# A change to a kernel

A Trainium2 kernel in raw Bass. Each change is traced through the code before it is run; then its result is given, and at the end why.

## The kernel

This version passes the check below. Parts that the changes do not touch are left out, as marked.

~~~python
import math
from contextlib import ExitStack
import concourse.bass as bass
from concourse import mybir
ALU = mybir.AluOpType
ACT = mybir.ActivationFunctionType
AX = mybir.AxisListType
F32 = mybir.dt.float32
F16 = mybir.dt.float16
F32R = mybir.dt.float32r
BF16 = mybir.dt.bfloat16
I32 = mybir.dt.int32
RMAX = bass.bass_isa.ReduceOp.max
P = 128
B, C, HW = 4, 64, 16
NB = HW * HW
M = B * NB
T = M // P
HALF = M // 2
# ... lines 20 to 23 left out
HEADS, NEXP, HID = 4, 4, 128
# ... lines 25 to 28 left out
LAST = M - 1
KEY0 = M * M
# ... lines 31 to 36 left out
BINS = 32
# ... lines 38 to 45 left out
LOTS = ((0, 4), (4, 7), (7, 8))
BIG = 1e30
WS, AH, AD = 16, 8, 8
KEYS, AG, QUADS = 32, 4, 4
VW = AG * AD + AG
# ... lines 51 to 56 stand in the diff
           ("same_quad", P, P), ("sel_hist", P, BINS), ("steps", P, STEPS), ("node", P, T)]
PARTS_B = [("w_attn", C, C), ("triu", C, C), ("w_gat", C, GD),
# ... lines 59 to 65 stand in the diff
def columns(parts):
    at, out = 0, {}
    for name, rows, n in parts:
        out[name] = (rows, at, n)
        at += n
    return out
def build(nc, x, edges, wa, wb, wc, wd, out):
    with ExitStack() as ctx:
        def sb(name, shape, dt=F32):
            return ctx.enter_context(nc.sbuf_tensor(name, shape, dt))
        made = {}
        def S(name):
            if name not in made:
                made[name] = ctx.enter_context(nc.semaphore(name))
            return made[name]
        WA, WB = (sb(n, [P, width(p)]) for n, p in (("WA", PARTS_A), ("WB", PARTS_B)))
        shared = sb("shared", [P, 2 * EC])
        EI = shared[:, :].bitcast(I32).rearrange("p (r c) -> p r c", r=2)
        WC = shared[:, 0:width(PARTS_C)]
        def places(*tensors):
            with ExitStack() as lot:
                return [lot.enter_context(nc.sbuf_tensor(name, [P, n], dt)) for name, n, dt in tensors]
        (FW12r,) = places(("FW12r", 2 * 2 * FE * HID, F32R))
        FW12 = FW12r[:, :].rearrange("p (k n) -> p k n", k=2)
        CT = sb("CT", [P, T, M])
        CTw = CT[:, :, :].rearrange("p i m -> p (i m)")
        (FW3r,) = places(("FW3r", 2 * FE * C, F32R))
# ... lines 93 to 96 left out
        for t, p in ((WA, PARTS_A), (WB, PARTS_B), (WC, PARTS_C)):
            for name, (rows, at, n) in columns(p).items():
                place[name] = t[0:rows, at:at + n]
        def W(name):
            return place[name]
        ident = W("ident")
        ps = ctx.enter_context(nc.psum_tensor("ps", [P, 8, 512], F32))
        X0 = sb("X0", [C + 1, M])
        x1 = sb("x1", [C, M])
        tok = sb("tok", [P, T, C])
        nrm = sb("nrm", [P, T, C])
        centred = sb("centred", [P, T, C])
        nrmT = sb("nrmT", [C + 1, M])
        vT = nrm
        _, FH, NR, NH, _, WQr, _, GT = places(("pad_f", 3584, F32), ("FHr", 4096, F32R), ("N4r", M, F32R), ("N4h", M, F32R),
                               ("pad_g", 1024, F32), ("WQr", 2 * QKV, F32R), ("pad_h", 4096 - 2 * QKV, F32), ("GTr", M, F32R))
        big = sb("big", [P, 96 * 256], F32)
        at = CT[:, 3:5, :].rearrange("p a n -> p (a n)").rearrange("p (i m) -> p i m", i=T)
        atT = CT[:, 5:7, :].rearrange("p a n -> p (a n)").rearrange("p (b u n) -> p b u n", b=B, u=2)
        small = sb("small", [P, 1024])
        ones = sb("ones", [P, P])
        mean64 = sb("mean64", [C, C])
        halfneg = sb("halfneg", [P, T])
        iota_h = sb("iota_h", [P, M], F16)
        zeros_h = sb("zeros_h", [P, 512], BF16)
        iota_i = CT[:, 0, :].bitcast(I32)
        def of_shared(a, n, dt=F32):
            return shared[:, a:a + n].bitcast(dt) if dt != F32 else shared[:, a:a + n]
        compi, srcc, dig, dlo = (of_shared(k * CC, CC, I32) for k in range(4))
# ... lines 126 to 132 stand in the diff
            return big[0:rows, a:a + n]
        def onehot_hist():
            n = BINS * HCH // 2
            return [CTw[:, k * n:(k + 1) * n].bitcast(BF16).rearrange("p (g q) -> p g q", q=4 * BINS) for k in range(2)]
        def same_dst(k, s):
            at0 = sum(SLOTS - 1 - j for j in range(k)) * P
            return part(0, SLOTS * M // 2).bitcast(BF16)[:, at0:at0 + (SLOTS - 1 - k) * P], (s - k - 1) * P
        def src_turned():
            return part(0, SLOTS * M // 2).bitcast(BF16).rearrange("p (b n) -> p b n", b=T)
        def src_hot():
            return part(0, SLOTS * M // 2).bitcast(BF16).rearrange("p (s m) -> p s m", s=SLOTS)
        def dst_hot():
            return part(SLOTS * M // 2, SLOTS * M // 2).bitcast(BF16).rearrange("p (s m) -> p s m", s=SLOTS)
        def edge_row(k):
            return part(SLOTS * M + (1 - k) * SLOTS * P // 2, SLOTS * P // 2).bitcast(F16)
        def same_dst_slot():
            return part(18432, SLOTS * P // 2).bitcast(BF16)
        def rank_wide():
            return part(17408, SLOTS * RANKS * SPLIT // 2).bitcast(BF16).rearrange("p (s n) -> p s n", s=SLOTS)
        def state():
            return part(20480, SLOTS * STATE // 2).bitcast(BF16).rearrange("p (s n) -> p s n", s=SLOTS)
        def logits():
            return part(23616, T * ENTRIES * HEADS)
        def weights():
            return part(23616 + T * ENTRIES * HEADS, T * ENTRIES * HEADS)
# ... lines 158 to 177 left out
        def q3():
            return part(0, 2 * M).rearrange("p (a n) -> p a n", a=2)
        def k3():
            return part(2 * M, 2 * M).rearrange("p (a n) -> p a n", a=2)
        def vx():
            return part(12288, T * QUADS * 2 * VW).rearrange("p (n a c) -> p n a c", n=T * QUADS, a=2)
        def wbias():
            return part(4672, KEYS)
        def near():
            return part(16896, T * AH * KEYS).rearrange("p (i a g k) -> p i a g k", i=T, a=2, g=AG)
        def pT():
            return part(14848, T * AH * KEYS).rearrange("p (i a q) -> p i a q", i=T, a=2)
        def scores_psum(r):
            b = 4 * (r in (1, 2))
            return ps[:, b:b + 4, 0:2 * 2 * KEYS]
# ... lines 193 to 196 left out
        def nrm2():
            return part(8704, T * P).rearrange("p (i c) -> p i c", i=T)
        def fsil(n):
            return part((n % 3) * 512, 512)
        def fhid(n):
            return part(1536 + (n % 4) * 512, 512)
        def fhid_r(n, k):
            return FH[:, (2 * (n % 4) + k) * 512:(2 * (n % 4) + k + 1) * 512]
# ... lines 205 to 211 stand in the diff
            return NR[:, :]
        def tokens_hi():
            return NH[:, :]
        def fw12_raw():
            return CTw[:, 2 * FE * HID:4 * FE * HID]
        def fw3_raw():
            return part(19968, FE * C)
        def fw_part(k):
            if k == 2:
                three = fw3_raw().rearrange("p (e n) -> p e n", e=FE)
                return three, FW3[:, :, 0, :], FW3[:, :, 1, :]
            c = slice((k - (k > 2)) * M, (k - (k > 2) + 1) * M)
            return fw12_raw()[:, c], FW12[:, 0, c], FW12[:, 1, c]
        def fdiff():
            return part(23040, P)
        def fexp():
            return part(23168, P)
        def gt(a, n):
            return gtmp[:, a:a + n]
        def gat_d():
            return gt(312, 8)
        def gat_e():
            return gt(320, 8)
        def cut(a, n, rows=P):
            return small[0:rows, a:a + n]
        nmax, ssum, rsum = cut(0, 8), cut(8, 8), cut(16, 8)
        st6, mv = cut(24, 48), cut(72, 16)
        vareps, rstd = cut(88, 8), cut(96, 8)
# ... lines 240 to 257 left out
        nothing = cut(836, T * RANKS)
# ... lines 259 to 290 left out
            def link(ins):
                count[0] += 1
                ins.then_inc(S(name), 1)
                eng.wait_ge(S(name), count[0])
                return ins
            return link
        def bank(b, n=512, rows=P):
            return ps[0:rows, b, 0:n]
        def bank2(b, rows=P):
            return ps[0:rows, b:b + 2, :].rearrange("p a n -> p (a n)")
# ... lines 301 to 304 left out
        def _(sp):
# ... lines 306 to 315 left out
            sp.dma_start(fw12_raw(), wd[:, 0:2 * FE * HID]).then_inc(S("wd_in"), 16)
            sp.dma_start(fw3_raw(), wd[:, 2 * FE * HID:]).then_inc(S("wd_in"), 16)
            sp.wait_ge(S("out_ready"), 2)
            sp.dma_start(out.rearrange("b c n -> c b n"), x1[:, :].rearrange("c (b n) -> c b n", b=B)).then_inc(S("out_done"), 16)
            sp.wait_ge(S("out_done"), 16)
        @block.gpsimd
        def _(pool):
# ... lines 323 to 333 left out
            def inv_sqrt(n, rows, cols):
                pool.wait_ge(S("vareps"), n)
                nc.gpsimd.tensor_tensor(rstd[0:rows, 0:cols], vareps[0:rows, 0:cols], halfneg[0:rows, 0:cols],
                                        ALU.pow).then_inc(S("rstd"), 1)
# ... lines 338 to 344 left out
            with pool.If(more > 0):
                pool.wait_ge(S("keys_counted"), 1)
                nc.gpsimd.partition_all_reduce(restall, rest, P, RMAX).then_inc(S("left_max"), 1)
                for n in range(HEADS * T):
                    pool.wait_ge(S("general_logits"), n + 1)
                    nc.gpsimd.tensor_tensor(general_row(6), euler.to_broadcast([P, M]), general_row(5),
# ... lines 351 to 353 left out
            pool.wait_ge(S("nrm2"), 1)
            nc.gpsimd.memset(vx(), 0.0).then_inc(S("vx"), 1)
            pool.wait_ge(S("vx"), 1)
            for g in range(AG):
                last = nc.gpsimd.memset(vx()[32 * g:32 * g + 32, :, :, AG * AD + g], 1.0)
# ... lines 359 to 364 stand in the diff
            for n in range(2 * FE):
                pool.wait_ge(S("fhid_hi"), n + 1)
                if n >= 4:
                    pool.wait_ge(S("f_psum"), n - 3)
                rest_of(fhid_r(n, 1), fhid(n), fhid_r(n, 0)).then_inc(S("fhid_lo"), 1)
        MORE_STEPS = 2 * ROUNDS + 3
        @block.tensor
        def _(pe):
            mm = nc.tensor.matmul
            def expert_hidden(pe, mm, e):
# ... lines 375 to 378 left out
                for h in range(2):
                    last = mm(bank(6 * (e % 2) + h), W("w1")[:, e * HID:(e + 1) * HID],
                              nrmT[0:C, h * HALF:(h + 1) * HALF], start=True, stop=True)
                last.then_inc(S("hid_psum"), 1)
            def expert_out(pe, mm, e):
                pe.wait_ge(S("gathered"), e + 1)
                pe.wait_ge(S("hid"), e + 1)
                mm(bank(e), ones[0:1, :], W("b2")[:, e * C:(e + 1) * C].unsqueeze(1).to_broadcast([1, T, C]),
                   start=True, stop=False)
                for i in range(T):
                    last = mm(ps[:, e, i * C:(i + 1) * C], hid(e)[:, i * P:(i + 1) * P],
                              W("w2")[:, e * C:(e + 1) * C], start=False, stop=i == T - 1)
                last.then_inc(S("expert_psum"), 1)
            def keep_warm(mm, n, b=7):
                for _ in range(n):
                    mm(bank(b), zeros_h[:, 0:P], zeros_h[:, 0:512], start=True, stop=True)
# ... lines 395 to 478 left out
            mm(ps[0:C, 4, 0:B], mean64[:, :], mv[0:C, 0:2 * B:2], start=True, stop=True).then_inc(S("gn_mean"), 1)
# ... lines 480 to 572 left out
            with pe.If(more > 0):
# ... lines 574 to 576 left out
                with pe.Fori(0, further) as r:
                    pe.wait_ge(S("more_onehot"), r + 1)
                    for n in range(2 * T):
                        pe.wait_ge(S("more_sb"), r * (2 * T) + (n if n >= 2 else 1))
                        for s in range(SLOTS):
                            last = mm(bank(6 + n % 2), dst_hot()[:, s, (n // 2) * P:(n // 2 + 1) * P],
                                      src_hot()[:, s, (n % 2) * HALF:(n % 2 + 1) * HALF], start=s == 0, stop=s == SLOTS - 1)
                        last.then_inc(S("more_psum"), 1)
                pe.wait_ge(S("more_sb"), further * (2 * T) + 1)
                for n in range(HEADS * (1 + NEXP)):
# ... lines 587 to 589 left out
                    for b in range(T):
                        c = b * 2 * HEADS + h if k == 0 else b * GD + h * NEXP + k - 1
                        column = (asd if k == 0 else h_sb)[:, c:c + 1]
                        last = mm(ps[:, 2 * (n % 2) + b // 4, (b % 4) * P:(b % 4 + 1) * P], column.to_broadcast([P, P]), ident,
                                  start=True, stop=True)
                    last.then_inc(S("general_row_psum"), 1)
            def transpose_twice(n):
                pe.wait_ge(S("nrm2"), n)
                for i in range(T):
                    last = nc.tensor.transpose(ps[:, i // 4, (i % 4) * P:(i % 4 + 1) * P], nrm2()[:, i, :], ident)
                last.then_inc(S("twice_psum"), 1)
            pe.wait_ge(S("t3"), 1)
# ... lines 602 to 608 stand in the diff
                    for a in range(2):
                        for l in range(2):
                            c = l * QKV + (2 * k + a) * P
                            last = mm(bank(4 * h + 2 * k + a), WQr[:, c:c + P], tokens_r()[:, h * HALF:(h + 1) * HALF],
                                      start=l == 0, stop=l == 1)
                    last.then_inc(S("k3_psum" if k else "q3_psum"), 1)
            def window_scores(pe, mm, r):
                for q in range(4):
                    i, a = 2 * r + q // 2, q % 2
                    for u in range(QUADS):
                        n = i * P + 32 * u
                        for g in range(AG):
                            last = mm(scores_psum(r)[32 * u:32 * u + 32, g, q * KEYS:(q + 1) * KEYS],
                                      q3()[32 * g:32 * g + 32, a, n:n + KEYS], k3()[32 * g:32 * g + 32, a, n:n + KEYS],
                                      start=True, stop=True)
                last.then_inc(S("s_psum"), 1)
            def window_turn(pe, r):
                pe.wait_ge(S("below_max"), r + 1)
                for q in range(4):
                    last = nc.tensor.transpose(ps[:, 4 + r, q * P:(q + 1) * P],
                                               near()[:, 2 * r + q // 2, q % 2].rearrange("p g k -> p (g k)"), ident)
# ... lines 630 to 646 left out
            for i in range(T):
                for l in range(2):
                    c = l * QKV + 4 * P
                    last = mm(ps[:, 0, i * C:(i + 1) * C], tokens_r()[:, i * P:(i + 1) * P], WQr[:, c:c + C], start=l == 0,
# ... lines 651 to 664 left out
            for h in range(2):
                pe.wait_ge(S("o3_sb"), h + 1)
                for i in range(4 * h, 4 * h + 4):
                    last = nc.tensor.transpose(ps[0:C, 2 + h, (i % 4) * P:(i % 4 + 1) * P], nrm[:, i, :], ident)
                last.then_inc(S("o3T_psum"), 1)
            for h in range(2):
                pe.wait_ge(S("o3T_sb"), h + 1)
                for i in range(4 * h, 4 * h + 4):
# ... lines 673 to 688 stand in the diff
                    pe.wait_ge(S("fw_lo"), (1, 2, 4, 5)[e // 4])
                if n >= 2:
                    pe.wait_ge(S("fhid_u"), n - 1)
                for k in range(2):
                    for l in range(2):
                        c = (2 * e + k) * HID
# ... lines 695 to 709 stand in the diff
            for n in range(2 * FE):
                if n >= 2:
                    f_hidden(pe, mm, n)
                if n == 4:
                    pe.wait_ge(S("fw_lo"), 3)
# ... lines 715 to 718 left out
                mm(bank(3 * (n % 2) + 2), selr[:, n // 2:n // 2 + 1].to_broadcast([P, P]),
                   GT[:, (n % 2) * HALF:(n % 2 + 1) * HALF], start=True, stop=True).then_inc(S("gate_rows"), 1)
            for n in range(2 * FE - 4, 2 * FE):
                f_out(pe, mm, n)
            for h in range(2):
                pe.wait_ge(S("facc_1" if h else "facc_0"), 1)
                mm(bank(h, rows=C), W("fold"), facc()[:, h * HALF:(h + 1) * HALF], start=True,
                   stop=True).then_inc(S("fold_psum"), 1)
        @block.scalar
        def _(act):
# ... lines 729 to 739 left out
            def edge_row_out(act, n):
                act.wait_ge(S("edge_rows"), n + 1)
                c = (n % 4) * 4 * P
                nc.scalar.copy(edge_row(n // 4)[:, c:c + 4 * P], bank(6 + n % 2)).then_inc(S("edge_rows_sb"), 1)
# ... lines 744 to 748 left out
            def found_out(act, half):
                act.wait_ge(S("found_psum"), half + 1)
                n = SLOTS // 2 * SPLIT
                nc.scalar.copy(h_found()[:, half * n:(half + 1) * n], ps[:, 3 + half, 0:n]).then_inc(S("found"), 1)
# ... lines 753 to 756 left out
            def expert_gelu(act, e):
                act.wait_ge(S("hid_psum"), e + 1)
                fn(hid(e), bank2(6 * (e % 2)), ACT.Gelu, bias=W("b1")[:, e:e + 1]).then_inc(S("hid"), 1)
            act.wait_ge(S("qk_psum"), 1)
            nc.scalar.copy(qs[:, :], bank2(0, C8)).then_inc(S("q_sb"), 1)
            act.wait_ge(S("v_psum"), 1)
            nc.scalar.copy(vT[:, :, :].rearrange("p i c -> p (i c)"), bank(4)).then_inc(S("v_sb"), 1)
# ... lines 764 to 767 left out
            for b in (1, 3):
                act.wait_ge(S("attnT"), b + 1)
                act.wait_ge(S("attnT_sb"), b)
                nc.scalar.copy(atT[:, b].rearrange("p u n -> p (u n)"), bank(b)).then_inc(S("attnT_sb"), 1)
# ... lines 772 to 790 left out
            nc.scalar.copy(Z, ps[0:PIX, 0:B, 256:256 + C]).then_inc(S("z_sb"), 1)
            hi_steps(act, 1)
            act.wait_ge(S("nrmT_psum"), 1)
            nc.scalar.copy(nrmT[0:C, :], bank2(0, C)).then_inc(S("nrmT_sb"), 1)
            ranks_wide(act, 0, SLOTS // 2)
            act.wait_ge(S("nrmT_psum"), 2)
            nc.scalar.copy(nrmT[0:C, :], bank2(0, C)).then_inc(S("nrmT_sb"), 1)
# ... lines 798 to 805 left out
            for e in range(NEXP):
                act.wait_ge(S("expert_psum"), e + 1)
                nc.scalar.copy(expert(e), bank(e)).then_inc(S("expert_sb"), 1)
# ... lines 809 to 811 left out
            nc.scalar.copy(WQr[:, 0:QKV], WC[:, 0:QKV]).then_inc(S("wqkv_hi"), 1)
            act.wait_ge(S("twice_psum"), 1)
            nc.scalar.copy(tokens_hi(), bank2(0)).then_inc(S("tokens_hi"), 1)
            nc.scalar.copy(tokens_r()[0:C, :], bank2(0, C)).then_inc(S("tokens_r"), 1)
            for h in range(2):
                act.wait_ge(S("q3_psum"), h + 1)
                nc.scalar.mul(q3()[:, :, h * HALF:(h + 1) * HALF], ps[:, 4 * h:4 * h + 2, :], float(AD) ** -0.5).then_inc(S("q3_sb"), 1)
            def weights_hi(k):
                raw, hi, _ = fw_part(k)
                nc.scalar.copy(hi, raw).then_inc(S("fw_hi"), 1)
            def turned_exp(act, r):
                act.wait_ge(S("sT_psum"), r + 1)
                fn(pT()[:, 2 * r:2 * r + 2].rearrange("p i a q -> p (i a q)"), bank(4 + r), ACT.Exp).then_inc(S("pT"), 1)
            act.wait_ge(S("v3_psum"), 1)
            act.wait_ge(S("vx"), 2)
            for k in range(3 * AG):
                last = nc.scalar.copy(own_values(k // AG, k % AG), values_psum(k // AG, k % AG))
# ... lines 829 to 832 left out
            for r in range(T // 2):
                turned_exp(act, r)
            for h in range(2):
                act.wait_ge(S("o3T_psum"), h + 1)
                nc.scalar.copy(nrmT[0:C, h * HALF:(h + 1) * HALF], bank(2 + h, rows=C)).then_inc(S("o3T_sb"), 1)
# ... lines 838 to 851 stand in the diff
                    act.wait_ge(S("f_psum"), n - 3)
                nc.scalar.copy(fhid_r(n, 0), fhid(n)).then_inc(S("fhid_hi"), 1)
            def silu(n):
                act.wait_ge(S("fhid_psum"), 2 * n + 1)
                if n >= 3:
                    act.wait_ge(S("fhid_u"), n - 2)
                fn(fsil(n), bank(3 * (n % 2)), ACT.Silu).then_inc(S("fsil"), 1)
# ... lines 859 to 861 left out
            act.wait_ge(S("gt_zero"), 1)
            nc.scalar.copy(GT[0:3 * FE, 0:HALF], bank(2, rows=3 * FE)).then_inc(S("gatesT"), 1)
            for n in range(2, 2 * FE):
                silu(n)
                hidden_hi(n - 2)
            hidden_hi(2 * FE - 2)
            hidden_hi(2 * FE - 1)
            act.wait_ge(S("f_psum"), 2 * FE)
            nc.scalar.copy(facc()[:, HALF:M], bank(7)).then_inc(S("facc_1"), 1)
        @block.vector
        def _(dve):
# ... lines 873 to 932 left out
            def l0():
# ... lines 934 to 955 left out
                for b in (0, 2):
# ... lines 957 to 959 left out
                    V.tensor_copy(atT[:, b].rearrange("p u n -> p (u n)"), bank(b)).then_inc(S("attnT_sb"), 1)
# ... lines 961 to 966 left out
                for h in range(2):
                    dve.wait_ge(S("l0_out"), h + 1)
                    V.scalar_tensor_tensor(out=x1[:, h * HALF:(h + 1) * HALF], in0=bank(h, rows=C), scalar=W("gamma"),
                                           in1=X0[0:C, h * HALF:(h + 1) * HALF], op0=ALU.mult,
                                           op1=ALU.add).then_inc(S("x1"), 1)
            def l1():
                dve.wait_ge(S("wa_in"), 16)
                link(V.tensor_scalar(later, iota_h[:, 0:P], W("node")[:, 0:1], None, ALU.is_gt))
                dve.wait_ge(S("x1"), 2)
# ... lines 976 to 992 left out
                V.tensor_tensor(gdc, gdc, mv[0:C, 1:2 * B:2], ALU.add).then_inc(S("gn_dev"), 1)
                edges(12)
                dve.wait_ge(S("gn_var"), 1)
                V.tensor_scalar(vareps[0:C, 0:B], ps[0:C, 4, 8:8 + B], EPS, None, ALU.add).then_inc(S("vareps"), 1)
                dve.wait_ge(S("rstd"), 1)
# ... lines 998 to 1007 left out
                V.tensor_scalar(nbd, W("b_seq"), -1.0, None, ALU.mult).then_inc(S("nbd"), 1)
# ... lines 1009 to 1034 left out
                link(V.reciprocal(dE, dE))
# ... lines 1036 to 1050 left out
                link(V.tensor_copy(tok[:, :, :].rearrange("p i c -> p (i c)"), bank(4)))
            def layer_norm(n, dup=False):
                for i in range(T):
                    last = V.bn_stats(st6[:, i * 6:i * 6 + 6], tok[:, i, :])
                link(last)
                for i in range(T):
                    last = V.bn_aggr(mv[:, 2 * i:2 * i + 2], st6[:, i * 6:i * 6 + 6])
                link(last)
                V.tensor_scalar(vareps, mv[:, 1:2 * T:2], EPS, None, ALU.add).then_inc(S("vareps"), 1)
                link(V.tensor_tensor(centred[:, :, :], tok[:, :, :], mv[:, 0:2 * T:2].unsqueeze(2).to_broadcast([P, T, C]),
# ... lines 1061 to 1068 stand in the diff
                    link(V.tensor_tensor(nrm2()[:, :, 0:C], centred[:, :, :], rs, ALU.mult))
                    ins = V.tensor_copy(nrm2()[:, :, C:2 * C], nrm2()[:, :, 0:C])
                else:
                    ins = V.tensor_tensor(nrm[:, :, :], centred[:, :, :], rs, ALU.mult)
                ins.then_inc(S("nrm2" if dup else "nrm"), 1)
            def l2_attention():
                layer_norm(2)
                dve.wait_ge(S("wb_in"), 16)
                link(V.tensor_tensor(Wm, W("w_attn"), W("triu"), ALU.mult))
# ... lines 1078 to 1085 left out
                tv = tok[:, :, :].rearrange("p i c -> p (i c)")
                V.tensor_tensor(tv, bank(4), tv, ALU.add).then_inc(S("t2"), 1)
                dve.wait_ge(S("t2"), 1)
            def edge_sources():
                dve.wait_ge(S("edges_in"), 32)
                link(V.tensor_scalar(big[:, SLOTS * 3 * M // 4:SLOTS * 3 * M // 4 + EC], EI[:, 0, :], float(LAST), -float(KEY0),
                                     ALU.min, ALU.add))
            def edge_keys():
                link(V.scalar_tensor_tensor(out=key[:, 0:EC], in0=EI[:, 1, :], scalar=-float(M),
                                            in1=big[:, SLOTS * 3 * M // 4:SLOTS * 3 * M // 4 + EC], op0=ALU.mult, op1=ALU.subtract))
# ... lines 1096 to 1118 left out
            def slot_ranks():
                dve.wait_ge(S("ranks"), 1)
                link(V.tensor_copy(rank, ps[:, 7, 0:SLOTS]))
                V.tensor_tensor(rank_hot.rearrange("p (s k) -> p s k", s=SLOTS), rank.unsqueeze(2).to_broadcast([P, SLOTS, RANKS]),
                                iota_h[:, 0:RANKS].unsqueeze(1).to_broadcast([P, SLOTS, RANKS]), ALU.is_equal).then_inc(S("rank_hot"), 1)
# ... lines 1124 to 1145 left out
            def general_path(more):
                with dve.If(more > 0):
# ... lines 1148 to 1157 left out
                    V.tensor_reduce(rest, big[:, 0:EC + CC], AX.X, ALU.add).then_inc(S("keys_counted"), 1)
# ... lines 1159 to 1171 left out
                    with dve.Fori(0, further) as r:
# ... lines 1173 to 1187 left out
                        for n in range(2 * T):
                            dve.wait_ge(S("more_psum"), r * (2 * T) + (n + 1))
                            piece = counts()[:, n // 2, (n % 2) * HALF:(n % 2 + 1) * HALF]
                            V.tensor_tensor(piece, bank(6 + n % 2), piece, ALU.add).then_inc(S("more_sb"), 1)
# ... lines 1192 to 1194 left out
            def general_attention():
# ... lines 1196 to 1199 left out
                for h in range(HEADS):
                    for k in range(1 + NEXP):
                        n = h * (1 + NEXP) + k
                        dve.wait_ge(S("general_row_psum"), n + 1)
                        V.tensor_copy(general_row(k), bank2(2 * (n % 2))).then_inc(S("general_row"), 1)
                    dve.wait_ge(S("general_row"), (h + 1) * (1 + NEXP))
                    for i in range(T):
# ... lines 1207 to 1213 left out
                        V.tensor_scalar(zed, zed, rest2, -80.0, ALU.subtract, ALU.max).then_inc(S("general_logits"), 1)
# ... lines 1215 to 1221 left out
            def graph_projections():
# ... lines 1223 to 1231 left out
                V.tensor_tensor(h_split()[:, :, 2, :], hr, h_split()[:, :, 1, :], ALU.subtract).then_inc(S("h_split"), 1)
# ... lines 1233 to 1238 left out
                V.tensor_reduce(asd, prod.rearrange("p (r k) -> p r k", k=NEXP), AX.X, ALU.add).then_inc(S("asd"), 1)
# ... lines 1240 to 1266 left out
            def graph_attention():
# ... lines 1268 to 1286 left out
                for m, (i0, i1) in enumerate(LOTS):
# ... lines 1288 to 1303 left out
                    most = top[:, i0 * HEADS:i1 * HEADS].rearrange("p (i h) -> p i h", i=lot)
                    link(V.tensor_reduce(most, every.rearrange("p i k h -> p i h k"), AX.X, ALU.max))
                    V.tensor_tensor(every, every, most.unsqueeze(2).to_broadcast([P, lot, ENTRIES, HEADS]),
                                    ALU.subtract).then_inc(S("below_top"), 1)
# ... lines 1308 to 1334 left out
                V.tensor_scalar(vareps, mv3[:, 1:2 * T:2], EPS, None, ALU.add).then_inc(S("vareps"), 1)
                link(V.tensor_tensor(g3, g3, mv3[:, 0:2 * T:2].unsqueeze(2).to_broadcast([P, T, GD]), ALU.subtract))
                dve.wait_ge(S("rstd"), 4)
# ... lines 1338 to 1342 left out
                m1, m2, oh1, oh2 = gt(192, 8), gt(200, 8), gt(208, 32), gt(240, 32)
                top2(sc, NEXP, m1, m2, oh1, oh2, gt(272, 32), gt(304, 8))
                V.tensor_tensor(gat_d(), m2, m1, ALU.subtract).then_inc(S("topd2"), 1)
                dve.wait_ge(S("gexp"), 1)
                g1, g2 = gt(328, 8), gt(336, 8)
# ... lines 1348 to 1350 left out
                gates = gt(344, 32)
# ... lines 1352 to 1354 left out
                link(V.tensor_tensor(prod.rearrange("p (e i c) -> p e i c", e=NEXP, i=T),
                                     experts().rearrange("p (e i c) -> p e i c", e=NEXP, i=T),
                                     gates.rearrange("p (i e) -> p e i", e=NEXP).unsqueeze(3).to_broadcast([P, NEXP, T, C]), ALU.mult))
                link(V.tensor_tensor(prod[:, 0:M], prod[:, 0:M], prod[:, M:2 * M], ALU.add))
                link(V.tensor_tensor(prod[:, 0:HALF], prod[:, 0:HALF], prod[:, HALF:M], ALU.add))
                tv = tok[:, :, :].rearrange("p i c -> p (i c)")
                V.tensor_tensor(tv, tv, prod[:, 0:HALF], ALU.add).then_inc(S("t3"), 1)
                dve.wait_ge(S("t3"), 1)
            def top2(vals, n, m1, m2, oh1, oh2, tmp, w):
                def by(z):
                    return z.rearrange("p (i k) -> p i k", i=T)
                def each(z):
                    return z.unsqueeze(2).to_broadcast([P, T, n])
                order = W("order")[:, 0:n].unsqueeze(1).to_broadcast([P, T, n])
                for m, oh in ((m1, oh1), (m2, oh2)):
                    link(V.tensor_reduce(m, by(vals), AX.X, ALU.max))
                    link(V.tensor_tensor(by(oh), by(vals), each(m), ALU.is_equal))
                    link(V.tensor_tensor(by(oh), by(oh), order, ALU.mult))
                    link(V.tensor_reduce(w, by(oh), AX.X, ALU.max))
                    link(V.tensor_tensor(by(oh), by(oh), each(w), ALU.is_equal))
                    if m is m1:
                        link(V.scalar_tensor_tensor(out=tmp, in0=oh, scalar=-BIG, in1=vals, op0=ALU.mult, op1=ALU.add))
                        vals = tmp
            def mix(gates, n, g1, g2, oh1, oh2):
                def by(z):
                    return z.rearrange("p (i k) -> p i k", i=T)
# ... lines 1381 to 1398 stand in the diff
                def below_max(r):
                    dve.wait_ge(S("s_psum"), r + 1)
                    mine = near()[:, 2 * r:2 * r + 2].rearrange("p i a g k -> p (i a) g k")
                    V.tensor_tensor(mine.rearrange("p q g k -> p g q k"), scores_psum(r).rearrange("p g (q k) -> p g q k", q=4),
                                    wbias().unsqueeze(1).unsqueeze(1).to_broadcast([P, AG, 4, KEYS]), ALU.add).then_inc(S("biased"), 1)
                    dve.wait_ge(S("biased"), r + 1)
                    mine = mine.rearrange("p q g k -> p (q g) k")
                    link(V.tensor_reduce(gt(16 * r, 16), mine, AX.X, ALU.max, negate=True))
                    V.tensor_tensor(mine, mine, gt(16 * r, 16).unsqueeze(2).to_broadcast([P, 16, KEYS]),
# ... lines 1408 to 1417 left out
                weights_lo(0)
                for h in range(2):
                    dve.wait_ge(S("weighted_psum"), h + 1)
                    o = ps[:, h, 0:8 * VW].rearrange("p (n c) -> p n c", n=8)
                    rd = gt(64 + 32 * h, 32).rearrange("p (n g) -> p n g", n=8)
                    link(V.reciprocal(rd, o[:, :, AG * AD:]))
                    V.tensor_tensor(nrm[:, 4 * h:4 * h + 4, :].rearrange("p i (a g d) -> p (i a) g d", a=2, g=AG),
                                    o[:, :, 0:AG * AD].rearrange("p n (g d) -> p n g d", g=AG),
                                    rd.unsqueeze(3).to_broadcast([P, 8, AG, AD]), ALU.mult).then_inc(S("o3_sb"), 1)
                weights_lo(1)
# ... lines 1428 to 1464 stand in the diff
                    if n >= 4:
                        dve.wait_ge(S("fhid_lo"), n - 3)
                        dve.wait_ge(S("fhid_hi"), n - 3)
                    V.tensor_tensor(fhid(n), bank(3 * (n % 2) + 2), fungated(n), ALU.mult).then_inc(S("fgated"), 1)
                def ungated(n):
                    dve.wait_ge(S("fsil"), n + 1)
                    dve.wait_ge(S("fhid_psum"), 2 * n + 2)
                    V.tensor_tensor(fungated(n), bank(3 * (n % 2) + 1), fsil(n), ALU.mult).then_inc(S("fhid_u"), 1)
                ungated(0)
                ungated(1)
                dve.wait_ge(S("gatesT_psum"), 1)
                dve.wait_ge(S("gt_zero"), 1)
                V.tensor_copy(GT[0:3 * FE, HALF:M], bank(5, rows=3 * FE)).then_inc(S("gatesT"), 1)
                gated(0)
# ... lines 1479 to 1484 stand in the diff
                for h in range(2):
                    half = x1[:, h * HALF:(h + 1) * HALF]
                    dve.wait_ge(S("fold_psum"), h + 1)
                    V.tensor_tensor(half, bank(h, rows=C), half, ALU.add).then_inc(S("out_ready"), 1)
# ... lines 1489 to 1495 left out
def packed(parts, pieces):
    import numpy as np
    out = np.zeros((P, width(parts)), np.float32)
    for name, (rows, at, n) in columns(parts).items():
        out[0:rows, at:at + n] = pieces[name].reshape(rows, n)
    return out
def layouts(v):
    import numpy as np
    f = np.float32
    def rows(w, b):
        return np.concatenate([w.T, b[None, :]], 0)
    def down(a, n):
        return np.concatenate([a] * n, 0)
    def diagonal(w):
        out = np.zeros((B, INNER, B, INNER), f)
# ... lines 1511 to 1528 left out
    window_bias = np.where(same, v["L3_attn_rel_bias"][key[None, :] % WS - pos[:, None] % WS + WS - 1], f(0.0))
    window_mask = np.where(same, f(0.0), f(-BIG))
# ... lines 1531 to 1546 left out
    a = {
        "ident": np.eye(P, dtype=f), "wqk": wqk,
        "wv": rows(v["L0_conv_Wv"], v["L0_conv_bv"]),
        "gamma": down(v["L0_conv_gamma"], C), "gn_w": v["L1_conv_gn_w"], "gn_b": v["L1_conv_gn_b"],
        "w_in": v["L1_conv_w_in"].T, "w_dw": down(v["L1_conv_w_dw"].reshape(INNER, 9), B),
        "w_seq": np.concatenate([diagonal(v["L1_conv_" + n]) for n in ("row_wd", "row_wv", "col_wd", "col_wv")], 1),
        "b_seq": down(np.stack([v["L1_conv_" + n] for n in ("row_bd", "row_bv", "col_bd", "col_bv")], 1), B),
        "w_out": down(v["L1_conv_w_out"].T, B), "upsample": upsample,
        "same_quad": np.tile(np.eye(4, dtype=f), (BINS, BINS)), "sel_hist": np.repeat(tiled_bins, 4, 0),
        "steps": down(0.5 - np.arange(BINS - STEPS, BINS, dtype=f)[None, :], P),
        "node": np.arange(M, dtype=f).reshape(T, P).T,
    }
    b = {
        "w_attn": v["L2_attn_W"], "triu": np.triu(np.ones((C, C), f), 1), "w_gat": v["L2_ffn_W_gat"],
        "att_row": down(np.concatenate([v["L2_ffn_att_src"].reshape(1, GD), v["L2_ffn_att_dst"].reshape(1, GD)], 1), P),
        "b_gat": down(v["L2_ffn_b_gat"][None, :], P), "ln_gamma": down(v["L2_ffn_ln_gamma"][None, :], P),
        "ln_beta": down(v["L2_ffn_ln_beta"][None, :], P), "order": down(FE - np.arange(FE, dtype=f)[None, :], P),
        "w1": v["L2_ffn_W1"].transpose(1, 0, 2), "b1": v["L2_ffn_b1"].T, "w2": v["L2_ffn_W2"].transpose(1, 0, 2),
        "b2": v["L2_ffn_b2"],
    }
# ... lines 1567 to 1573 stand in the diff
    d = {
        "fw12": down(np.stack([v["L3_ffn_w1"].transpose(1, 0, 2), v["L3_ffn_w2"].transpose(1, 0, 2)], 2).reshape(C, -1), 2),
        "fw3": v["L3_ffn_w3"].transpose(1, 0, 2),
    }
    return packed(PARTS_A, a), packed(PARTS_B, b), packed(PARTS_C, c), packed(PARTS_D, d)
def kernel(**inputs):
    import numpy as np
    import concourse.bacc as bacc
    from concourse.bass_utils import run_bass_kernel_spmd
    v = {name: np.asarray(a) for name, a in inputs.items()}
# ... lines 1584 to 1589 left out
    r = run_bass_kernel_spmd(nc, [{n: np.ascontiguousarray(a) for n, a in arrays.items()}], core_ids=[0])
    return r.results[0]["out"].reshape(B, C, HW, HW)
~~~

## The check

Each version is built for the chip and then run in the instruction-level simulator with its race detector on. The run must end, and the outputs must be finite and agree with the reference within bounds. A version can fail by a data race, a semaphore race, a deadlock, NaN or inf, wrong values, a read of memory that it has not written, or a refusal by the build. The simulator fills memory that was never written with NaN and refuses most reads of bytes that still belong to an earlier tile. The race detector takes semaphore waits and drains, with what follows from them, as order. Queue order serves between TensorE's matmuls and transposes, except in the row-tile case below; on another engine it does not order a compute instruction's write after an earlier compute instruction's read, whatever the distance. It also counts as data races, when nothing orders them, two engines on one PSUM bank and 32-partition quadrant, reads included; two matmuls from different row tiles of one tiling mode into one bank and quadrant; and two Pool instructions in which different Q7 cores both read or both write the same 16 partitions, the cores being counted from each operand's start partition. A wait on an engine's compute instruction covers its earlier compute instructions. Most reads of SBUF or PSUM bytes last written under another tensor's name are refused, padding included.

## Change 1, to the kernel above

~~~diff
--- before.py
+++ after.py
@@ -51,6 +51,7 @@
 QKV = 4 * P + C
 FE = 16
 EPS = 1e-5
+FAR = 3e38
 PARTS_A = [("ident", P, P), ("wqk", C + 1, 32 + C8), ("wv", C + 1, C), ("gamma", C, 1),
            ("gn_w", C, 1), ("gn_b", C, 1), ("w_in", C, 2 * INNER), ("w_dw", P, 9),
            ("w_seq", P, 4 * P), ("b_seq", P, 4), ("w_out", P, C), ("upsample", PIX, NB),
@@ -59,7 +60,7 @@
            ("att_row", P, 2 * GD), ("b_gat", P, GD), ("ln_gamma", P, GD), ("ln_beta", P, GD),
            ("order", P, FE), ("w1", C, NEXP * HID), ("b1", HID, NEXP), ("w2", HID, NEXP * C), ("b2", 1, NEXP * C)]
 PARTS_C = [("wq_pad", P, 2 * P), ("wk_pad", P, 2 * P), ("wv3", P, C), ("w_proj", C + 1, C),
-           ("window_bias", P, KEYS), ("window_mask", P, KEYS), ("gate", C + 1, FE), ("sel_gate", P, FE), ("fold", P, C)]
+           ("window_bias", P, KEYS), ("window_mask", P, KEYS), ("gate", C, FE), ("gate_bias", P, FE), ("sel_gate", P, FE), ("fold", P, C)]
 PARTS_D = [("fw12", P, 2 * FE * HID), ("fw3", HID, FE * C)]
 def width(parts):
     return sum(n for _, _, n in parts)
@@ -126,7 +127,6 @@
         far, hi16, lo16 = (of_shared(4 * CC + k * CC // 2, CC // 2, BF16) for k in range(3))
         comp, keptall = of_shared(6 * CC, CC), of_shared(7 * CC, CC)
         gtmp = sb("gtmp", [P, 640])
-        gates_hi = sb("gates_hi", [P, T * FE], F32R)
         selr = sb("selr", [P, FE], F32R)
         block = ctx.enter_context(nc.Block())
         def part(a, n, rows=P):
@@ -205,7 +205,7 @@
         def fungated(n):
             return part(16896 + (n % 3) * 512, 512)
         def gates48():
-            return part(18432, T * 3 * FE).rearrange("p (i k) -> p i k", i=T)
+            return FH[:, 3072:3072 + T * 3 * FE].rearrange("p (i k) -> p i k", i=T)
         def facc():
             return part(18944, M)
         def tokens_r():
@@ -359,6 +359,8 @@
             last.then_inc(S("vx"), 1)
             pool.wait_ge(S("weighted_psum"), 2)
             nc.gpsimd.memset(GT[:, :].bitcast(F32), 0.0).then_inc(S("gt_zero"), 1)
+            pool.wait_ge(S("gt_zero"), 1)
+            nc.gpsimd.memset(gates48().bitcast(F32), 0.0).then_inc(S("gates_zero"), 1)
             inv_sqrt(6, P, T)
             def rest_of(lo, full, hi):
                 return nc.gpsimd.tensor_tensor(lo, full, hi.bitcast(F32), ALU.subtract)
@@ -602,7 +604,7 @@
             keep_warm(mm, 9)
             transpose_twice(1)
             keep_warm(mm, 4)
-            pe.wait_ge(S("tokens_r"), 2)
+            pe.wait_ge(S("tokens_r"), 3)
             pe.wait_ge(S("wqkv_lo"), 1)
             for h in range(2):
                 for k in range(2):
@@ -673,16 +675,25 @@
                     last = mm(ps[:, 4 + h, (i % 4) * C:(i % 4 + 1) * C], nrmT[:, i * P:(i + 1) * P], W("w_proj"),
                               start=True, stop=True)
                 last.then_inc(S("l3_out"), 1)
-            keep_warm(mm, 14)
-            transpose_twice(2)
             keep_warm(mm, 4)
-            pe.wait_ge(S("nrmT4_sb"), 1)
-            for i in range(T):
-                last = mm(ps[:, 4, i * FE:(i + 1) * FE], nrmT[:, i * P:(i + 1) * P], W("gate"), start=True, stop=True)
-            last.then_inc(S("logit_psum"), 1)
+            pe.wait_ge(S("t4_half"), 2)
             for i in range(T):
                 last = nc.tensor.transpose(ps[0:C, 6 + i // 4, (i % 4) * P:(i % 4 + 1) * P], tok[:, i, :], ident)
             last.then_inc(S("tokT_psum"), 1)
+            keep_warm(mm, 8, 5)
+            pe.wait_ge(S("centred"), 1)
+            for h in range(2):
+                for i in range(4 * h, 4 * h + 4):
+                    last = nc.tensor.transpose(ps[0:C, 2 + h, (i % 4) * P:(i % 4 + 1) * P], centred[:, i, :], ident)
+                last.then_inc(S("centredT_psum"), 1)
+            keep_warm(mm, 3, 5)
+            for h in range(2):
+                pe.wait_ge(S("centredT_half" if h else "centredT_sb"), 1)
+                for i in range(4 * h, 4 * h + 4):
+                    last = mm(ps[:, 4, i * FE:(i + 1) * FE], nrmT[0:C, i * P:(i + 1) * P], W("gate"), start=True, stop=True)
+            last.then_inc(S("logit_psum"), 1)
+            transpose_twice(2)
+            keep_warm(mm, 8, 5)
             def f_hidden(pe, mm, n):
                 e, h = n // 2, n % 2
                 if h == 0 and e % 4 == 0:
@@ -695,15 +706,16 @@
                         last = mm(bank(3 * (n % 2) + k), FW12[:, l, c:c + HID], tokens_r()[:, h * HALF:(h + 1) * HALF],
                                   start=l == 0, stop=l == 1)
                     last.then_inc(S("fhid_psum"), 1)
-            pe.wait_ge(S("tokens_r"), 4)
+            pe.wait_ge(S("tokens_r"), 5)
             f_hidden(pe, mm, 0)
+            pe.wait_ge(S("tokens_r"), 6)
             pe.wait_ge(S("ldiff"), 1)
             f_hidden(pe, mm, 1)
             pe.wait_ge(S("tokT"), 1)
-            keep_warm(mm, 18)
+            keep_warm(mm, 3, 5)
             pe.wait_ge(S("gates48"), 1)
             for i in range(T):
-                last = nc.tensor.transpose(ps[0:3 * FE, 2 + 3 * (i // 4), (i % 4) * P:(i % 4 + 1) * P], gates48()[:, i, :], ident)
+                last = nc.tensor.transpose(ps[0:3 * FE, 2 + 3 * (i // 4), (i % 4) * P:(i % 4 + 1) * P], gates48()[:, i, :].bitcast(F32), ident)
             last.then_inc(S("gatesT_psum"), 1)
             pe.wait_ge(S("selr"), 1)
             pe.wait_ge(S("gatesT"), 2)
@@ -838,14 +850,15 @@
             for k in range(2, 5):
                 weights_hi(k)
             nc.scalar.copy(selr[:, :], W("sel_gate")).then_inc(S("selr"), 1)
+            act.wait_ge(S("tokT_psum"), 1)
+            nc.scalar.copy(x1[:, :], bank2(6, C)).then_inc(S("tokT"), 1)
+            act.wait_ge(S("centredT_psum"), 1)
+            nc.scalar.copy(nrmT[0:C, 0:HALF], bank(2, rows=C)).then_inc(S("centredT_sb"), 1)
             act.wait_ge(S("twice_psum"), 2)
-            nc.scalar.copy(nrmT[0:C, :], bank2(0, C)).then_inc(S("nrmT4_sb"), 1)
             nc.scalar.copy(tokens_hi(), bank2(0)).then_inc(S("tokens_hi"), 1)
             nc.scalar.copy(tokens_r()[0:C, :], bank2(0, C)).then_inc(S("tokens_r"), 1)
             act.wait_ge(S("ldiff"), 1)
             fn(fexp(), fdiff(), ACT.Exp).then_inc(S("fexp"), 1)
-            act.wait_ge(S("tokT_psum"), 1)
-            nc.scalar.copy(x1[:, :], bank2(6, C)).then_inc(S("tokT"), 1)
             def hidden_hi(n):
                 act.wait_ge(S("fgated"), n + 1)
                 if n >= 4:
@@ -1061,8 +1074,6 @@
                                      ALU.subtract))
                 if n <= 3:
                     edges(8)
-                if n == 6:
-                    weights_lo(2)
                 dve.wait_ge(S("rstd"), n)
                 rs = rstd.unsqueeze(2).to_broadcast([P, T, C])
                 if dup:
@@ -1381,18 +1392,21 @@
                 V.tensor_tensor(by(gates), by(oh1), g1.unsqueeze(2).to_broadcast([P, T, n]), ALU.mult)
                 link(V.tensor_tensor(by(oh2), by(oh2), g2.unsqueeze(2).to_broadcast([P, T, n]), ALU.mult))
                 link(V.tensor_tensor(gates, gates, oh2, ALU.add))
-            def tokens_lo(n):
+            def tokens_lo(n, h):
                 dve.wait_ge(S("tokens_hi"), n)
-                dve.wait_ge(S("tokens_r"), 2 * n - 1)
-                V.tensor_tensor(tokens_r()[C:P, :], ps[C:P, 0:2, :].rearrange("p a n -> p (a n)"), tokens_hi()[C:P, :].bitcast(F32),
+                dve.wait_ge(S("tokens_r"), 3 * n - 2)
+                c = slice(h * HALF, (h + 1) * HALF)
+                V.tensor_tensor(tokens_r()[C:P, c], ps[C:P, h, :], tokens_hi()[C:P, c].bitcast(F32),
                                 ALU.subtract).then_inc(S("tokens_r"), 1)
             def window_attention():
                 layer_norm(5, dup=True)
                 dve.wait_ge(S("wc_in"), 16)
+                link(V.memset(gt(256, 64), -FAR))
                 link(V.tensor_tensor(wbias(), W("window_bias"), W("window_mask"), ALU.add))
                 dve.wait_ge(S("wqkv_hi"), 1)
                 V.tensor_tensor(WQr[:, QKV:2 * QKV], WC[:, 0:QKV], WQr[:, 0:QKV].bitcast(F32), ALU.subtract).then_inc(S("wqkv_lo"), 1)
-                tokens_lo(1)
+                tokens_lo(1, 0)
+                tokens_lo(1, 1)
                 for h in range(2):
                     dve.wait_ge(S("k3_psum"), h + 1)
                     V.tensor_copy(k3()[:, :, h * HALF:(h + 1) * HALF], ps[:, 4 * h + 2:4 * h + 4, :]).then_inc(S("k3_sb"), 1)
@@ -1428,37 +1442,57 @@
                 for h in range(2):
                     dve.wait_ge(S("l3_out"), h + 1)
                     tv = tok[:, 4 * h:4 * h + 4, :].rearrange("p i c -> p (i c)")
-                    link(V.tensor_tensor(tv, bank(4 + h, 4 * C), tv, ALU.add))
+                    V.tensor_tensor(tv, bank(4 + h, 4 * C), tv, ALU.add).then_inc(S("t4_half"), 1)
+                dve.wait_ge(S("t4_half"), 2)
             def weights_lo(k):
                 raw, hi, lo = fw_part(k)
                 dve.wait_ge(S("fw_hi"), k + 1)
                 V.tensor_tensor(lo, raw, hi.bitcast(F32), ALU.subtract).then_inc(S("fw_lo"), 1)
             def last_ffn():
-                layer_norm(6, dup=True)
-                lg, m1, m2, oh1, oh2 = gt(64, 128), gt(192, 8), gt(200, 8), gt(208, 128), gt(336, 128)
-                def by(z):
+                for i in range(T):
+                    last = V.bn_stats(st6[:, i * 6:i * 6 + 6], tok[:, i, :])
+                link(last)
+                for i in range(T):
+                    last = V.bn_aggr(mv[:, 2 * i:2 * i + 2], st6[:, i * 6:i * 6 + 6])
+                link(last)
+                V.tensor_scalar(vareps, mv[:, 1:2 * T:2], EPS, None, ALU.add).then_inc(S("vareps"), 1)
+                V.tensor_tensor(centred[:, :, :], tok[:, :, :], mv[:, 0:2 * T:2].unsqueeze(2).to_broadcast([P, T, C]),
+                                ALU.subtract).then_inc(S("centred"), 1)
+                dve.wait_ge(S("centred"), 1)
+                dve.wait_ge(S("centredT_psum"), 2)
+                V.tensor_copy(nrmT[0:C, HALF:M], bank(3, rows=C)).then_inc(S("centredT_half"), 1)
+                dve.wait_ge(S("rstd"), 6)
+                link(V.tensor_tensor(nrm2()[:, :, 0:C], centred[:, :, :], rstd.unsqueeze(2).to_broadcast([P, T, C]), ALU.mult))
+                V.tensor_copy(nrm2()[:, :, C:2 * C], nrm2()[:, :, 0:C]).then_inc(S("nrm2"), 1)
+                weights_lo(2)
+                def by(z, n=FE):
                     return z.rearrange("p (i k) -> p i k", i=T)
-                weights_lo(3)
-                weights_lo(4)
+                def each(z):
+                    return z.unsqueeze(2).to_broadcast([P, T, FE])
+                lg, most, two, marked = gt(64, 128), gt(192, 64), gt(256, 64), gt(320, 128)
+                gates, total = gt(448, 128), gt(576, 8)
                 dve.wait_ge(S("logit_psum"), 1)
-                link(V.tensor_reduce(m1, by(ps[:, 4, 0:T * FE]), AX.X, ALU.max))
-                V.tensor_tensor(by(fdiff()), by(ps[:, 4, 0:T * FE]), m1.unsqueeze(2).to_broadcast([P, T, FE]),
-                                ALU.subtract).then_inc(S("ldiff"), 1)
-                tokens_lo(2)
+                link(V.tensor_tensor(by(lg), by(ps[:, 4, 0:T * FE]), each(rstd), ALU.mult))
+                link(V.tensor_tensor(by(lg), by(lg), W("gate_bias").unsqueeze(1).to_broadcast([P, T, FE]), ALU.add))
+                for i in range(T):
+                    last = V.max(most[:, 8 * i:8 * i + 8], lg[:, FE * i:FE * (i + 1)])
+                link(last)
+                V.tensor_tensor(by(fdiff()), by(lg), each(most[:, 0::8]), ALU.subtract).then_inc(S("ldiff"), 1)
+                link(V.tensor_copy(by(two)[:, :, 0:2], by(most)[:, :, 0:2]))
+                for i in range(T):
+                    last = V.match_replace(marked[:, FE * i:FE * (i + 1)], two[:, 8 * i:8 * i + 8], lg[:, FE * i:FE * (i + 1)], FAR)
+                link(last)
+                tokens_lo(2, 0)
                 dve.wait_ge(S("fexp"), 1)
-                top2(fexp(), FE, m1, m2, oh1, oh2, lg, gt(464, 8))
-                link(V.memset(gates48(), 0.0))
-                g0, g1, g2 = gt(472, 8), gt(480, 8), gt(488, 8)
-                link(V.tensor_tensor(g0, m1, m2, ALU.add))
-                link(V.reciprocal(g0, g0))
-                V.tensor_tensor(g1, m1, g0, ALU.mult)
-                link(V.tensor_tensor(g2, m2, g0, ALU.mult))
-                gates = gt(496, 128)
-                mix(gates, FE, g1, g2, oh1, oh2)
-                link(V.tensor_copy(gates_hi[:, :], gates))
-                V.tensor_copy(gates48()[:, :, 0:FE], by(gates_hi[:, :].bitcast(F32)))
-                V.tensor_tensor(gates48()[:, :, 2 * FE:3 * FE], by(gates), by(gates_hi[:, :].bitcast(F32)),
+                link(V.scalar_tensor_tensor(out=gates, in0=marked, scalar=FAR, in1=fexp(), op0=ALU.is_equal, op1=ALU.mult))
+                link(V.tensor_reduce(total, by(gates), AX.X, ALU.add))
+                link(V.reciprocal(total, total))
+                link(V.tensor_tensor(by(gates), by(gates), each(total), ALU.mult))
+                dve.wait_ge(S("gates_zero"), 1)
+                link(V.tensor_copy(gates48()[:, :, 0:FE], by(gates)))
+                V.tensor_tensor(gates48()[:, :, 2 * FE:3 * FE], by(gates), gates48()[:, :, 0:FE].bitcast(F32),
                                 ALU.subtract).then_inc(S("gates48"), 1)
+                tokens_lo(2, 1)
                 def gated(n):
                     dve.wait_ge(S("fhid_u"), n + 1)
                     dve.wait_ge(S("gate_rows"), n + 1)
@@ -1479,6 +1513,8 @@
                 for n in range(2, 2 * FE):
                     ungated(n)
                     gated(n - 1)
+                    if n in (5, 9):
+                        weights_lo(n // 4 + 2)
                 gated(2 * FE - 1)
                 dve.wait_ge(S("f_psum"), 2 * FE - 1)
                 V.tensor_copy(facc()[:, 0:HALF], bank(6)).then_inc(S("facc_0"), 1)
@@ -1567,7 +1603,7 @@
     c = {
         "wq_pad": down(by_group(qkv[0:C]), 2), "wk_pad": down(by_group(qkv[C:2 * C]), 2), "wv3": down(qkv[2 * C:3 * C].T, 2),
         "w_proj": rows(v["L3_attn_w_proj"], v["L3_attn_b_proj"]), "window_bias": window_bias, "window_mask": window_mask,
-        "gate": np.concatenate([v["L3_ffn_gate_w"], v["L3_ffn_gate_b"][None, :]], 0),
+        "gate": v["L3_ffn_gate_w"], "gate_bias": down(v["L3_ffn_gate_b"][None, :], P),
         "sel_gate": np.concatenate([np.eye(FE, dtype=f), np.zeros((FE, FE), f), np.eye(FE, dtype=f), np.zeros((P - 3 * FE, FE), f)], 0),
         "fold": down(np.eye(C, dtype=f), 2),
     }
~~~

### Trace

1. The hunks in order.
- FAR = 3e38 is added.
- PARTS_C: "gate" shrinks to C rows and "gate_bias" [P, FE] is new.
- The tensor gates_hi is dropped.
- gates48 moves from big[18432:] to FH[3072:3456] (F32R).
- Pool adds a memset of gates48 with gates_zero.
- PE waits tokens_r 3 in the fifth norm. The layer-six order becomes tok transposes (banks 6, 7), centred transposes (2, 3), logits (4), transpose_twice(2) (0, 1). After the tok transposes keep_warm goes to bank 5.
- The waits before f_hidden(0) and f_hidden(1) become tokens_r 5 and 6.
- ScalarE moves the x1 copy and copies bank 2 into nrmT.
- weights_lo(2) leaves layer_norm.
- tokens_lo gets a half index.
- last_ffn is rewritten with max and match_replace. weights_lo(3) and (4) move into the expert loop.
- The host arrays for gate and gate_bias follow.

2. Width of WC: 256+256+64+64+32+32+16+16+16+64 = 816, formerly 800. It slices `shared` [P, 2*EC]. EC stands in omitted lines, so nothing is claimed. gates_hi gives back 512 bytes, so space does not grow.

3. Do the new bytes of gates48 collide? FH follows pad_f (3584) in the overlay of big, so FH[3072:3456] is big[6656:7040]. q3 and k3 end at 4096, wbias at 4704; vx starts at 12288 and nrm2 at 8704. Inside FH, 3072 is slot 6, which is fhid_r(3, 0). That write needs fgated 4, hence gate_rows 4, and those PE matmuls follow the gates48 transposes. The middle 16 columns come from the Pool memset, and DVE waits gates_zero before its writes. The reads go under the name FHr, as do the writes. This one holds.

4. Pool chain: `pool.wait_ge(S("gt_zero"), 1)`, then the memset, then inv_sqrt(6), which needs vareps 6 from DVE. DVE waits rstd 6 with nothing on Pool behind it blocked. No cycle.

5. Logit maths: centred·W, times rstd, plus bias, equals the old (centred·rstd)·W plus bias, since that norm had no gamma. Operands are nrmT[0:C, ...] and gate[0:C], K = 64 on both sides. nrmT halves: ScalarE writes 0:HALF (centredT_sb), DVE writes HALF:M (centredT_half), and PE waits each. The earlier nrmT readers are PE matmuls ahead of the transposes whose semaphores the two writers await. Closed.

6. Top-2: `link(V.memset(gt(256, 64), -FAR))` runs in window_attention. Later printed gt users there cover 0..128, so columns 256..320 survive up to the copy of the two maxima per token. match_replace marks the two entries with FAR, and the other six needles equal -FAR, which no logit equals. The `is_equal` mask times fexp, divided by its sum, gives the two normalised gates. Each stage is linked. The values are right.

7. fw_lo counts: weights_lo(0), (1), (2) give 3. In the loop n = 5 gives k = 3 (count 4) and n = 9 gives k = 4 (count 5). PE needs 1 at n = 0, 2 at n = 8, 3 before the output, 4 at n = 16, 5 at n = 24. Each DVE step that produces a count needs only earlier f_hidden products. No deadlock.

8. PSUM of the early part. Banks 6 and 7 are filled by the tok transposes and read by ScalarE; keep_warm afterwards uses bank 5. Bank 5 was read by DVE in the l3_out add, and PE has waited t4_half 2. Bank 2 is read by ScalarE and bank 3 by DVE, each awaited before its half of the logits. Bank 4 is read by DVE into lg before ldiff, and f_hidden(1), which writes banks 3 and 4, waits ldiff. These are ordered.

9. tokens_r counts. Fifth norm: ScalarE gives 1, tokens_lo(1, 0) gives 2, tokens_lo(1, 1) gives 3, and PE waits 3. Sixth: ScalarE gives 4, tokens_lo(2, 0) waits 3*2-2 = 4 and gives 5, tokens_lo(2, 1) gives 6. Count 5 therefore means that the first half alone is done.

10. Does f_hidden(0) disturb anything that tokens_lo(2, 1) still needs? In SBUF, f_hidden(0) reads tokens_r()[:, 0:512] and tokens_lo(2, 1) writes columns 512:1024, which are disjoint. In PSUM, transpose_twice(2) writes `ps[:, i // 4, ...]`: tokens 4 to 7 land in bank 1. tokens_lo(2, 1) reads `ps[C:P, h, :]` with h = 1, which is bank 1, partitions 64..127.

11. f_hidden(0) writes `bank(3*(n % 2) + k)`: for n = 0, k = 0 is bank 0 and k = 1 is bank 1, all 128 partitions, 512 columns. Its waits are `pe.wait_ge(S("tokens_r"), 5)` and fw_lo 1, met long before. n >= 2 adds the fhid_u wait, not n = 0. So the matmuls for k = 1 may start after tokens_lo(2, 0).

12. On DVE, tokens_lo(2, 0) is followed by the fexp wait, the gates product, reduce, reciprocal, multiply, the gates_zero wait, the hi and lo writes, and only then tokens_lo(2, 1). No DVE increment that PE awaits before f_hidden(0) comes after tokens_lo(2, 1). The wait for 6 stands after f_hidden(0) in the PE stream. In the old text both halves were read by a single instruction before count 4, so bank 1 was free.

13. Consequence: a TensorE write to bank 1, quadrants 2 and 3, is unordered against a VectorE read of the same bytes. In the likely timing the first matmuls overwrite the transposed tokens before they are read, so the low half for columns 512:1024 would also hold garbage. The Trainium skill's page on PSUM asks that two engines be semaphore-guarded by bank × quadrant; here they are not.

14. Weighing: the bank 1 pair is unordered on every schedule. The wrong values would be a consequence of it, and the race detector should report the pair itself. The width in step 2 is the only unseen item. Forecast: a data race between f_hidden(0), k = 1, and tokens_lo(2, 1).

Verdict before the run: it fails with a data race (chance of passing: 4 in 100).

### Result

The version failed with a data race.

~~~text
PsumBankConflict: PSUM bank conflict (core 0): DVE READ(ps) and the earlier PE WRITE(ps) both use PSUM bank 1, partitions 64-95, and nothing orders them: the earlier instruction is PE instruction #1183 and engine DVE is only synchronized with PE instructions through #1171.
Prior Instruction I-2087 :  PE Matmult out=[dt.float32@ps_set+512:[[4096, 128], [1, 512]]] in=[dt.float32r@N4r_set:[[1024, 128], [1, 512]], dt.float32r@FW12r_set+4224:[[8192, 128], [1, 128]]] start_tensor_calc=False stop_tensor_calc=True tile_size=(128, 128) tile_position=(0, 0)  update:S[fhid_psum]++1
Current Instruction I-5007 : DVE TensorTensor wait:S[tokens_r]>=4 out=[dt.float32r@N4r_set+66048:[[1024, 64], [1, 512]]] in=[dt.float32@ps_set+262656:[[4096, 64], [1, 512]], dt.float32@N4h_set+66048:[[1024, 64], [1, 512]]] op=AluOpType.subtract  update:S[tokens_r]++1
~~~

## Trying a fix

Steps 11 to 13 found it: I-2087, PE #1183, is `f_hidden(0)`'s closing k = 1 matmul into bank 1; I-5007 is `tokens_lo(2, 1)` reading it. A repair needs count 6 before k = 1 only; k = 0, bank 0, may keep count 5.

~~~diff
--- before.py
+++ after.py
@@ -702,4 +702,6 @@
                     pe.wait_ge(S("fhid_u"), n - 1)
                 for k in range(2):
+                    if n == 0 and k == 1:
+                        pe.wait_ge(S("tokens_r"), 6)
                     for l in range(2):
                         c = (2 * e + k) * HID
@@ -709,5 +711,4 @@
             pe.wait_ge(S("tokens_r"), 5)
             f_hidden(pe, mm, 0)
-            pe.wait_ge(S("tokens_r"), 6)
             pe.wait_ge(S("ldiff"), 1)
             f_hidden(pe, mm, 1)
~~~

Count 6 is posted by the bank 1 read itself, so k = 1 now follows it. No cycle: nothing that VectorE awaits before `tokens_lo(2, 1)`, such as logits, `fexp`, `gates_zero` and tokens, needs `f_hidden(0)`. Bank 0 is released by count 5, and `f_hidden(1)` inherits count 6. No space or total changes. What remains is a fault hidden later, in the gate transposes or the expert loop's `weights_lo`, or wrong gate values. Chance of passing: 87 in 100.

The patched version passed the check.

The run confirms that this order is free of races and deadlock in the simulator; the patched version was not run on a chip. The patch cures the fault. It gives up the overlap of the k = 1 matmuls with the gate arithmetic and keeps the early k = 0. "A repair needs count 6 before k = 1 only" is too strict: a transpose of tokens 4 to 7 into a bank that is free by then, and that TensorE does not write again before count 6, would also serve.

## Why change 1 failed

The deciding rule comes from the message and the Trainium skill's PSUM page: two engines on one bank and quadrant need a semaphore between them. In the first kernel one DVE instruction read both halves, and PE waited for its increment, count 4, before `f_hidden(0)`. A chip would be harmed: the matmul may destroy the transposed tokens before they are read, or collide with the read and raise the hardware error.

The trace in hindsight. Steps 9 to 12 decided the case and hold.

Step 14 is false in "the only unseen item": step 6 also rests on left-out lines, since the survival of the `-FAR` fill was checked against "printed gt users" only, and lines 1408 to 1417 are not printed. Step 2 rests on the unseen EC; its 816 and 800 recount correctly.

Step 7 is false in "needs only earlier f_hidden products": `weights_lo(3)` follows `gated(4)`, which also waits for `gate_rows`, `fhid_lo` and `fhid_hi`; its conclusion of no deadlock stands. Step 13's "likely timing" agrees with the message, which calls the PE write the earlier of the two; the message reports no wrong values. The patched version passes, and the patch changes neither the gate arithmetic nor the width of WC, which settles the doubts of steps 2 and 6 for the simulator.

To carry over. When one read of a multi-bank PSUM result is split so that the matmul engine can start after the first part, check every bank and quadrant that the early matmuls write against those that the later part still reads, not only the SBUF columns they consume.
